# A change to a kernel

A Trainium2 kernel in Tile for eight cores. Each change is traced through the code before it is run; then its result is given, and at the end why.

## The inputs

From the reference program:

~~~python
kernel_name = 'mk_conv_attn_hybrid_d2_conv_nchw128_340f67'
~~~

The reference program's inputs, by name, type and shape, before any split over the cores:

~~~text
x: bfloat16 [8, 128, 64, 64]
L0_conv_W_in: bfloat16 [128, 512]
L0_conv_conv_w: bfloat16 [256, 2]
L0_conv_conv_b: bfloat16 [256]
L0_conv_W_x: bfloat16 [256, 40]
L0_conv_W_dt: bfloat16 [8, 256]
L0_conv_b_dt: bfloat16 [256]
L0_conv_A_log: bfloat16 [256, 16]
L0_conv_D: bfloat16 [256]
L0_conv_W_out: bfloat16 [256, 128]
L0_conv_gn_gamma: bfloat16 [128]
L0_conv_gn_beta: bfloat16 [128]
L1_attn_W1: bfloat16 [256, 16]
L1_attn_b1: bfloat16 [16]
L1_attn_w2: bfloat16 [16, 1]
L1_attn_b2: bfloat16 [1]
L1_ffn_gate_w: bfloat16 [64, 128]
L1_ffn_gate_b: bfloat16 [64]
L1_ffn_weight1: bfloat16 [64, 129, 512]
L1_ffn_weight2: bfloat16 [64, 513, 128]
~~~

## The kernel

This version passes the check below. Parts that the changes do not touch are left out, as marked.

~~~python
import numpy as np
import concourse.bass as bass
import concourse.tile as tile
from concourse import mybir
from concourse.kernels.custom_comms.mesh import (
    tile_mesh_allgather_device,
    tile_mesh_alltoall_device,
)
BF = mybir.dt.bfloat16
F32 = mybir.dt.float32
ALU = mybir.AluOpType
AF = mybir.ActivationFunctionType
GROUPS8 = [list(range(8))]
L = 4096
LN2_50 = 34.657359027997264
# ... lines 16 to 22 left out
def _tables():
    ident = np.eye(128, dtype=np.float32)
    upper = np.triu(np.ones((128, 128), np.float32), 1)
    grp = np.kron(np.eye(4), np.ones((32, 32))).astype(np.float32) / (32.0 * L)
# ... lines 27 to 31 left out
    return ident, upper, grp, signs
class _Act:
# ... lines 34 to 38 left out
    def _after(self, ins, first):
        info = mybir.DependencyInfo(mybir.DependencyClass.NoSync, mybir.DependencyReason.DATA)
        self.tc.add_manual_dep(ins.ins, first.ins.name, info, reason="act table order")
    def activation(self, *args, **kw):
        i = self.sc.activation(*args, **kw)
        if self.load is not None:
            self._after(i, self.load)
        self.since.append(i)
        return i
    def table(self, name):
        load = self.sc.preload_act_table_set(name)
        for i in self.since:
            self._after(load, i)
        if self.load is not None and not self.since:
            self._after(load, self.load)
        self.load, self.since = load, []
def kernel(tc: tile.TileContext, ins: dict, outs: list) -> None:
    nc = tc.nc
    V, G, T = nc.vector, nc.gpsimd, nc.tensor
    S = _Act(tc)
    out = outs[0]
    ident_np, upper_np, grp_np, signs_np = _tables()
    ident_d = nc.inline_tensor(ident_np, name="ident_tab")
    upper_d = nc.inline_tensor(upper_np, name="upper_tab")
    grp_d = nc.inline_tensor(grp_np, name="grp_tab")
    signs_d = nc.inline_tensor(signs_np, name="signs_tab")
    bc_dram = nc.dram_tensor("bc_scratch", [32, 2, 2048], BF)
    with tc.tile_pool(name="outer", bufs=1) as op:
        xt = op.tile([128, L + 2], BF, name="xt")
        o_sb = op.tile([128, L], F32, name="o_sb")
        ident = op.tile([128, 128], F32, name="ident")
        identb = op.tile([128, 128], BF, name="identb")
        upper = op.tile([128, 128], BF, name="upper")
        grp = op.tile([128, 128], F32, name="grp")
# ... lines 73 to 78 stand in the diff
            nc.sync.dma_start(out=xt[:, 2 + 1024 * i : 2 + 1024 * (i + 1)], in_=xin[:, 1024 * i : 1024 * (i + 1)])
        S.dma_start(out=ident[:], in_=ident_d[:, :])
        S.dma_start(out=grp[:], in_=grp_d[:, :])
        G.dma_start(out=identb[:], in_=ident_d[:, :])
        G.dma_start(out=upper[:], in_=upper_d[:, :])
        V.memset(ones16[:], 1.0)
        def col(ap):
            return ap.rearrange("(p o) -> p o", o=1)
        with (
            tc.tile_pool(name="mam", bufs=1) as mp,
            tc.tile_pool(name="mw", bufs=2) as mw,
            tc.tile_pool(name="mw3", bufs=3) as mw3,
            tc.tile_pool(name="bcp", bufs=5) as bcp,
            tc.tile_pool(name="tmpp", bufs=1) as tmpp,
        ):
# ... lines 94 to 109 left out
            S.dma_start(out=win[:], in_=ins["L0_conv_W_in"][:, :])
            S.dma_start(out=cw[:], in_=ins["L0_conv_conv_w"].rearrange("d k -> (d k)").rearrange("(o f) -> o f", o=1).partition_broadcast(128))
            S.dma_start(out=wx[:], in_=ins["L0_conv_W_x"].rearrange("(h p) n -> p h n", p=128))
            S.dma_start(out=wdt[:], in_=ins["L0_conv_W_dt"][:, :])
            S.dma_start(out=wout[:], in_=ins["L0_conv_W_out"].rearrange("(h p) n -> p h n", p=128))
            S.dma_start(out=alogb[:], in_=ins["L0_conv_A_log"].rearrange("(h p) n -> p h n", p=128))
            for i, k in enumerate(("L0_conv_conv_b", "L0_conv_b_dt", "L0_conv_D")):
                for h in range(2):
                    G.dma_start(out=smallb[:, 2 * i + h : 2 * i + h + 1], in_=col(ins[k][128 * h : 128 * (h + 1)]))
            G.dma_start(out=smallb[:, 6:7], in_=col(ins["L0_conv_gn_gamma"][:]))
            G.dma_start(out=smallb[:, 7:8], in_=col(ins["L0_conv_gn_beta"][:]))
            V.tensor_copy(small[:], smallb[:])
            V.tensor_copy(gam[:], small[:, 6:8])
            bdt30 = mp.tile([128, 2], F32, name="bdt30")
            c30 = mp.tile([128, 1], F32, name="c30")
            V.tensor_scalar(bdt30[:], small[:, 2:4], -1.0, 30.0, op0=ALU.mult, op1=ALU.add)
            V.memset(c30[:], 30.0)
            cwv = cw[:].rearrange("p (d k) -> p d k", k=2)
            V.tensor_tensor(w0[:], win[:, 0:256], cwv[:, :, 0], op=ALU.mult)
            V.tensor_tensor(w1[:], win[:, 0:256], cwv[:, :, 1], op=ALU.mult)
            for h in range(2):
# ... lines 131 to 136 stand in the diff
                    for p in range(2):
                        for h in range(2):
                            ps = pps.tile([128, 1024], F32, name="pj")
                            for q in range(2):
                                ks = slice(1024 * half + 512 * q, 1024 * half + 512 * (q + 1))
                                pv = prv[:, ks, 1] if p == 0 else cur[:, ks, 0]
                                T.matmul(ps[:, 512 * q : 512 * q + 512], w1[:, 128 * h : 128 * h + 128], cur[:, ks, p], start=True, stop=False)
                                T.matmul(ps[:, 512 * q : 512 * q + 512], w0[:, 128 * h : 128 * h + 128], pv, start=False, stop=True)
                            S.activation(xh[:, h, p, 1024 * half : 1024 * half + 1024], ps[:], AF.Silu, bias=small[:, h : h + 1])
                    for p in range(2):
                        ps = pps.tile([128, 1024], F32, name="pj")
                        for q in range(2):
                            ks = slice(1024 * half + 512 * q, 1024 * half + 512 * (q + 1))
                            for h in range(2):
                                T.matmul(ps[0:40, 512 * q : 512 * q + 512], wx[:, h, :], xh[:, h, p, ks], start=(h == 0), stop=(h == 1))
                        V.tensor_copy(xd[:, p, 1024 * half : 1024 * half + 1024], ps[0:40, :])
                    hs = slice(1024 * half, 1024 * half + 1024)
                    nc.sync.dma_start(out=bc_dram[:, :, hs], in_=xd[8:40, :, hs])
                for p in range(2):
                    for h in range(2):
                        for half in range(2):
                            ps = pps.tile([128, 1024], F32, name="pj")
                            for q in range(2):
# ... lines 160 to 165 stand in the diff
            with (
                tc.tile_pool(name="psq", bufs=4, space=bass.MemoryType.PSUM) as psq,
                tc.tile_pool(name="psy", bufs=1, space=bass.MemoryType.PSUM) as psy,
            ):
                ch = {}
                it = {}
                def bcast(ap):
                    return ap.unsqueeze(1).to_broadcast([128, 2, 512])
                def prep_mm(c, h, p):
                    d = ch.setdefault(c, {})
                    ks = slice(512 * c, 512 * c + 512)
# ... lines 177 to 184 left out
                    T.matmul(ps[:], wdt[:, 128 * h : 128 * h + 128], xd[0:8, p, ks], start=True, stop=True)
                    S.activation(d["dt"][:, h, p, :], ps[:], AF.Identity, bias=small[:, 2 + h : 3 + h])
                    S.activation(tmp[:, p, :], ps[:], AF.Relu, scale=-1.0, bias=bdt30[:, h : h + 1])
                def prep_act(c, h):
                    tmp = ch[c]["tmp"]
                    S.activation(tmp[:], tmp[:], AF.Exp, scale=-1.0, bias=c30[:])
                    S.activation(tmp[:], tmp[:], AF.Ln, bias=1.0)
                def prep_dt(c, h):
                    d = ch[c]
                    ks = slice(512 * c, 512 * c + 512)
                    V.tensor_tensor(d["dt"][:, h, :, :], d["dt"][:, h, :, :], d["tmp"][:], op=ALU.max)
                    G.tensor_tensor(d["u"][:, h, :, :], d["dt"][:, h, :, :], xh[:, h, :, ks], op=ALU.mult)
                    G.tensor_tensor(d["dts"][:, h, :], d["dt"][:, h, 0, :], d["dt"][:, h, 1, :], op=ALU.add)
                def prep_cb1(c):
                    d = ch[c]
                    ks = slice(512 * c, 512 * c + 512)
# ... lines 201 to 204 left out
                    G.tensor_tensor(cbp[:], bc16[:, 0, :], bc16[:, 1, :], op=ALU.mult)
                def prep_cb2(c):
                    d = ch[c]
                    ps = psq.tile([128, 512], F32, name="q")
                    T.matmul(ps[:], ones16[:], d["cbp"][:], start=True, stop=True)
                    d["wcb"] = wcb = mw.tile([128, 2, 512], BF, name="wcb")
                    for h in range(2):
                        V.tensor_tensor(wcb[:, h, :], ps[:], d["u"][:, h, 0, :], op=ALU.mult)
# ... lines 213 to 225 left out
                def load(i):
                    c, n = divmod(i, 16)
                    ks = slice(512 * c, 512 * c + 512)
                    d = it[i] = {}
                    d["bc"] = bc = bcp.tile([128, 2, 2, 512], BF, name="bc")
                    for z in range(2):
                        nc.sync.dma_start(out=bc[:, z, :, :], in_=bc_dram[16 * z + n : 16 * z + n + 1, :, ks].partition_broadcast(128))
                def exps(i):
# ... lines 234 to 237 left out
                    for h in range(2):
                        S.activation(d["a"][:, h, :, :], k["dt"][:, h, :, :], AF.Exp, scale=aneg[:, h, n : n + 1])
                        S.activation(d["P"][:, h, :], k["dts"][:, h, :], AF.Exp, scale=aneg[:, h, n : n + 1])
                def b_even(i):
                    d, k = it[i], ch[i // 16]
                    d["be"] = mw3.tile([128, 2, 512], BF, name="be")
                    V.tensor_tensor(d["be"][:], k["u"][:, :, 0, :], bcast(d["bc"][:, 0, 0, :]), op=ALU.mult)
                def b_odd(i):
                    d, k = it[i], ch[i // 16]
                    d["bo"] = mw3.tile([128, 2, 512], BF, name="bo")
                    G.tensor_tensor(d["bo"][:], k["u"][:, :, 1, :], bcast(d["bc"][:, 0, 1, :]), op=ALU.mult)
# ... lines 249 to 279 left out
                def ge_op(i):
                    d = it[i]
                    d["ge"] = mw.tile([128, 2, 512], BF, name="ge")
                    V.tensor_tensor(d["ge"][:], d["ca"][:], d["H"][:, :, 0:512], op=ALU.mult)
                def go_op(i):
                    d = it[i]
                    d["go"] = mw.tile([128, 2, 512], BF, name="go")
                    G.tensor_tensor(d["go"][:], d["H"][:, :, 1:513], bcast(d["bc"][:, 1, 1, :]), op=ALU.mult)
                def y_mm(i):
                    c, n = divmod(i, 16)
                    ks = slice(512 * c, 512 * c + 512)
                    d, k = it[i], ch[c]
                    if n == 0:
                        k["ye"] = psy.tile([128, 2, 512], F32, name="ye")
                        k["yo"] = psy.tile([128, 2, 512], F32, name="yo")
                        for h in range(2):
                            T.matmul(k["ye"][:, h, :], diagd[:, h, :], xh[:, h, 0, ks], start=True, stop=False)
                            T.matmul(k["ye"][:, h, :], identb[:], k["wcb"][:, h, :], start=False, stop=False)
                            T.matmul(k["yo"][:, h, :], diagd[:, h, :], xh[:, h, 1, ks], start=True, stop=False)
                    for h in range(2):
                        T.matmul(k["ye"][:, h, :], identb[:], d["ge"][:, h, :], start=False, stop=(n == 15))
                    for h in range(2):
                        T.matmul(k["yo"][:, h, :], identb[:], d["go"][:, h, :], start=False, stop=(n == 15))
                    del it[i]
                def gate(c):
                    k = ch[c]
                    ks = slice(512 * c, 512 * c + 512)
                    k["yg"] = mw.tile([128, 2, 2, 512], BF, name="yg")
                    V.tensor_tensor(k["yg"][:, :, 0, :], k["ye"][:], sz[:, :, 0, ks], op=ALU.mult)
                    V.tensor_tensor(k["yg"][:, :, 1, :], k["yo"][:], sz[:, :, 1, ks], op=ALU.mult)
                def proj(c, p):
                    k = ch[c]
                    ps = psq.tile([128, 512], F32, name="q")
                    for h in range(2):
                        T.matmul(ps[:], wout[:, h, :], k["yg"][:, h, p, :], start=(h == 0), stop=(h == 1))
                    ov = o_sb[:, 1024 * c : 1024 * c + 1024].rearrange("c (k p) -> c p k", p=2)
                    j = 2 * c + p
                    S.activation(ov[:, p, :], ps[:], AF.Identity, accum_out=gstat[:, 0, j : j + 1])
                    sq = mw.tile([128, 512], BF, name="sq")
                    S.activation(sq[:], ps[:], AF.Square, accum_out=gstat[:, 1, j : j + 1])
# ... lines 320 to 323 left out
                E = mybir.EngineType
                with tc.manual_schedule(engines={E.PE, E.DVE, E.Pool, E.Activation}):
# ... lines 326 to 334 left out
                    for i in range(64):
# ... lines 336 to 356 left out
                        if i + 2 < 64:
                            b_even(i + 2)
                        if i > 0:
                            y_mm(i - 1)
                        if n == 2 and c > 0:
                            proj(c - 1, 0)
                        if n == 3 and c > 0:
                            proj(c - 1, 1)
                        if 4 <= n <= 13 and pieces:
                            pieces.pop(0)()
                    y_mm(63)
# ... lines 368 to 387 stand in the diff
                tc.tile_pool(name="aps1", bufs=1, space=bass.MemoryType.PSUM) as nps,
# ... lines 389 to 456 stand in the diff
                        V.bn_aggr(mv[:, k, 0:2], st6[:, k, :])
                    V.tensor_scalar(mv[:, :, 2], mv[:, :, 1], 1e-5, None, op0=ALU.add)
                def rstd(mv):
# ... lines 460 to 467 stand in the diff
                    V.tensor_copy(ttok[:, 4 * c : 4 * c + 4, :], ps[:])
                def f_stat(c):
                    d = fe[c]
                    d["mv"] = aw.tile([128, 4, 4], F32, name="mv")
                    stats(ttok[:, 4 * c : 4 * c + 4, :], d["mv"])
                def f_rstd(c):
                    rstd(fe[c]["mv"])
                def f_xln(c):
                    mv = fe[c]["mv"]
# ... lines 477 to 517 stand in the diff
                    for k in range(4):
# ... lines 519 to 676 stand in the diff
                first = True
                for e in range(8):
                    for hc in range(4):
                        hs = slice(128 * hc, 128 * hc + 128)
                        T.matmul(ph[:, e, hc, :], fw1[:, e, hs], pool_r[:, :, e], start=first, stop=False, skip_group_check=True)
# ... lines 682 to 688 stand in the diff
                for e in range(8):
                    for hc in range(4):
                        T.matmul(po[:, :, e], fw2[:, e, hc, :], hT[:, e, hc, :], start=first, stop=False, skip_group_check=True)
                        first = False
                    T.matmul(po[:, :, e], fw2b[:, e, :], ones[:], start=False, stop=True, skip_group_check=True)
                o_s = fp.tile([128, 8, 8], BF, name="o_s")
                o_r = fp.tile([128, 8, 8], BF, name="o_r")
                V.tensor_copy(o_s[:], po[:])
                tile_mesh_alltoall_device(tc, o_r[:], o_s[:], replica_groups=GROUPS8)
                psb = fps.tile([64, 128], BF, name="pt")
                T.transpose(psb[:], o_r[:].rearrange("p a b -> p (a b)"), identb[:])
                oe = fp.tile([64, 128], BF, name="oe")
                V.tensor_copy(oe[:], psb[:])
                fin = fp.tile([128, L], BF, name="fin")
                every = fp.tile([128, 8, L], BF, name="every")
                for c in range(8):
                    cs = slice(512 * c, 512 * c + 512)
                    ps = fps.tile([128, 512], F32, name="pf")
                    T.matmul(ps[:], oe[:], psel[:, cs], start=True, stop=True)
                    V.tensor_tensor(fin[:, cs], ps[:], o_sb[:, cs], op=ALU.add)
                tile_mesh_allgather_device(tc, every[:], fin[:], "R p f -> S p R f", replica_groups=GROUPS8)
# ... lines 710 to 712 left out
~~~

## The check

Each version is built for the chip and then run in the instruction-level simulator with its race detector on. The run must end, and the outputs must be finite and agree with the reference within bounds. A version can fail by a data race, a semaphore race, a deadlock, NaN or inf, wrong values, a read of memory that it has not written, or a refusal by the build. The simulator fills memory that was never written with NaN and refuses most reads of bytes that still belong to an earlier tile. Tile gives a tile its slot at its first write; tiles of one tag take their slots in the order in which the code first writes them, while other ready work may be reordered; a deadlock over slots is found when the kernel is built.

## Change 1, to the kernel above

~~~diff
--- before.py
+++ after.py
@@ -73,6 +73,18 @@
         ones16 = op.tile([16, 128], BF, name="ones16")
         gam = op.tile([128, 2], F32, name="gam")
         gstat = op.tile([128, 2, 8], F32, name="gstat")
+        w1t = op.tile([128, 2, 16], BF, name="w1t")
+        w2b = op.tile([16, 1], BF, name="w2b")
+        b1b = op.tile([16, 1], BF, name="b1b")
+        b1f = op.tile([16, 1], F32, name="b1f")
+        b2b = op.tile([128, 1], BF, name="b2b")
+        b2f = op.tile([128, 1], F32, name="b2f")
+        gbb = op.tile([64, 1], BF, name="gbb")
+        gb = op.tile([64, 1], F32, name="gb")
+        gwb = op.tile([64, 128], BF, name="gwb")
+        gwt = op.tile([128, 64], BF, name="gwt")
+        sgn = op.tile([16, 512], BF, name="sgn")
+        coef = op.tile([128, 4], F32, name="coef")
         xin = ins["x"].rearrange("b c h w -> (b c) (h w)")
         V.memset(xt[:, 0:2], 0.0)
         for i in range(4):
@@ -131,6 +143,13 @@
                 V.tensor_scalar(diagd[:, h, :], identb[:], small[:, 4 + h : 5 + h], None, op0=ALU.mult)
             cur = xt[:, 2 : 2 + L].rearrange("c (k p) -> c k p", p=2)
             prv = xt[:, 0:L].rearrange("c (k p) -> c k p", p=2)
+            G.dma_start(out=sgn[:], in_=signs_d[:, :])
+            nc.sync.dma_start(out=w1t[:], in_=ins["L1_attn_W1"].rearrange("(z p) a -> p z a", p=128))
+            nc.sync.dma_start(out=w2b[:], in_=ins["L1_attn_w2"][:, :])
+            nc.sync.dma_start(out=b1b[:], in_=col(ins["L1_attn_b1"][:]))
+            nc.sync.dma_start(out=b2b[:], in_=col(ins["L1_attn_b2"][:]).partition_broadcast(128))
+            nc.sync.dma_start(out=gwb[:], in_=ins["L1_ffn_gate_w"][:, :])
+            nc.sync.dma_start(out=gbb[:], in_=col(ins["L1_ffn_gate_b"][:]))
             S.table("silu_and_others")
             with tc.tile_pool(name="pps", bufs=4, space=bass.MemoryType.PSUM) as pps:
                 for half in range(2):
@@ -160,6 +179,16 @@
                                 ks = slice(1024 * half + 512 * q, 1024 * half + 512 * (q + 1))
                                 T.matmul(ps[:, 512 * q : 512 * q + 512], win[:, 256 + 128 * h : 384 + 128 * h], cur[:, ks, p], start=True, stop=True)
                             S.activation(sz[:, h, p, 1024 * half : 1024 * half + 1024], ps[:], AF.Silu)
+                V.tensor_copy(b1f[:], b1b[:])
+                V.tensor_copy(b2f[:], b2b[:])
+                V.tensor_copy(gb[:], gbb[:])
+                ps = pps.tile([128, 1024], F32, name="pj")
+                for i in range(4):
+                    T.matmul(ps[:, i : i + 1], sgn[:, 128 * i : 128 * i + 128], w2b[:], start=(i == 0), stop=(i == 3), skip_group_check=True)
+                V.tensor_copy(coef[:], ps[:, 0:4])
+                psb = pps.tile([128, 2048], BF, name="pj")
+                T.transpose(psb[:, 0:64], gwb[:], identb[0:64, 0:64])
+                V.tensor_copy(gwt[:], psb[:, 0:64])
             S.table("natural_log_exp_and_others")
             S.activation(aneg[:], alogb[:], AF.Exp)
             V.tensor_scalar(aneg[:], aneg[:], -1.0, None, op0=ALU.mult)
@@ -368,20 +397,19 @@
                     gate(3)
                     proj(3, 0)
                     proj(3, 1)
-        with (
-            tc.tile_pool(name="att", bufs=1) as ap,
-            tc.tile_pool(name="tailp", bufs=1) as tp,
-        ):
+        with tc.tile_pool(name="tailp", bufs=1) as tp:
             lg = tp.tile([64, L], F32, name="lg")
+            cand = tp.tile([64, 64], F32, name="cand")
+            ncm = tp.tile([64, 8], F32, name="ncm")
+            csum = tp.tile([64, 8], F32, name="csum")
             xln2 = tp.tile([128, 32, 128], BF, name="xln2")
-            gwt = tp.tile([128, 64], F32, name="gwt")
-            gb = tp.tile([64, 1], F32, name="gb")
             fw1 = tp.tile([128, 8, 512], BF, name="fw1")
             fw1b = tp.tile([1, 8, 512], BF, name="fw1b")
             fw2 = tp.tile([128, 8, 4, 128], BF, name="fw2")
             fw2b = tp.tile([1, 8, 128], BF, name="fw2b")
             with (
                 tc.tile_pool(name="attb", bufs=1) as bp,
+                tc.tile_pool(name="aw1", bufs=1) as aw1,
                 tc.tile_pool(name="aw", bufs=2) as aw,
                 tc.tile_pool(name="aw3", bufs=3) as aw3,
                 tc.tile_pool(name="aps", bufs=3, space=bass.MemoryType.PSUM) as dps,
@@ -389,68 +417,43 @@
             ):
                 gs = bp.tile([128, 2], F32, name="gs")
                 gsc = bp.tile([128, 8], F32, name="gsc")
-                w1t = bp.tile([128, 2, 16], BF, name="w1t")
-                w2b = bp.tile([16, 1], BF, name="w2b")
-                b1b = bp.tile([16, 1], BF, name="b1b")
-                b1f = bp.tile([16, 1], F32, name="b1f")
-                b2b = bp.tile([128, 1], BF, name="b2b")
-                b2f = bp.tile([128, 1], F32, name="b2f")
-                gbb = bp.tile([64, 1], BF, name="gbb")
-                gwb = bp.tile([64, 128], BF, name="gwb")
-                sgn = bp.tile([16, 512], BF, name="sgn")
-                coef = bp.tile([128, 4], F32, name="coef")
                 Vt = bp.tile([128, 4, L], BF, name="Vt")
                 xln = bp.tile([128, 32, 130], BF, name="xln")
                 ttok = bp.tile([128, 32, 128], F32, name="ttok")
-                G.dma_start(out=sgn[:], in_=signs_d[:, :])
-                nc.sync.dma_start(out=w1t[:], in_=ins["L1_attn_W1"].rearrange("(z p) a -> p z a", p=128))
-                nc.sync.dma_start(out=w2b[:], in_=ins["L1_attn_w2"][:, :])
-                nc.sync.dma_start(out=b1b[:], in_=col(ins["L1_attn_b1"][:]))
-                nc.sync.dma_start(out=b2b[:], in_=col(ins["L1_attn_b2"][:]).partition_broadcast(128))
-                nc.sync.dma_start(out=gwb[:], in_=ins["L1_ffn_gate_w"][:, :])
-                nc.sync.dma_start(out=gbb[:], in_=col(ins["L1_ffn_gate_b"][:]))
                 nc.sync.dma_start(out=fw1[:], in_=ins["L1_ffn_weight1"][:, 0:128, :].rearrange("e d h -> d e h"))
                 nc.sync.dma_start(out=fw1b[:], in_=ins["L1_ffn_weight1"][:, 128:129, :].rearrange("e o h -> o e h"))
                 for e in range(8):
                     nc.sync.dma_start(out=fw2[:, e, :, :], in_=ins["L1_ffn_weight2"][e, 0:512, :].rearrange("(c p) o -> p c o", p=128))
                 nc.sync.dma_start(out=fw2b[:], in_=ins["L1_ffn_weight2"][:, 512:513, :].rearrange("e z o -> z e o"))
-                V.tensor_copy(b1f[:], b1b[:])
-                V.tensor_copy(b2f[:], b2b[:])
-                V.tensor_copy(gb[:], gbb[:])
                 G.memset(xln[:, :, 128:129], 1.0)
-                ps = nps.tile([128, 2, 512], F32, name="av")
-                for i in range(4):
-                    T.matmul(ps[:, 0, i : i + 1], sgn[:, 128 * i : 128 * i + 128], w2b[:], start=(i == 0), stop=(i == 3), skip_group_check=True)
-                V.tensor_copy(coef[:], ps[:, 0, 0:4])
-                psb = nps.tile([128, 512], BF, name="x")
-                T.transpose(psb[:, 0:64], gwb[:], identb[0:64, 0:64])
-                V.tensor_copy(gwt[:], psb[:, 0:64])
-                S.table("natural_log_exp_and_others")
                 V.tensor_reduce(gs[:], gstat[:, :, 0:8], axis=mybir.AxisListType.X, op=ALU.add)
-                ps = nps.tile([128, 2, 512], F32, name="av")
-                T.matmul(ps[:, 0, 0:2], grp[:], gs[:], start=True, stop=True)
-                V.tensor_copy(gsc[:, 0:2], ps[:, 0, 0:2])
+                ps = nps.tile([128, 512], F32, name="x")
+                T.matmul(ps[:, 0:2], grp[:], gs[:], start=True, stop=True)
+                V.tensor_copy(gsc[:, 0:2], ps[:, 0:2])
                 V.tensor_tensor(gsc[:, 2:3], gsc[:, 0:1], gsc[:, 0:1], op=ALU.mult)
                 V.tensor_tensor(gsc[:, 3:4], gsc[:, 1:2], gsc[:, 2:3], op=ALU.subtract)
                 V.tensor_scalar(gsc[:, 3:4], gsc[:, 3:4], 1e-5, None, op0=ALU.add)
                 S.activation(gsc[:, 4:5], gsc[:, 3:4], AF.Ln)
                 S.activation(gsc[:, 4:5], gsc[:, 4:5], AF.Exp, scale=-0.5)
+                S.table("silu_and_others")
                 V.tensor_tensor(gsc[:, 5:6], gsc[:, 4:5], gam[:, 0:1], op=ALU.mult)
                 V.tensor_tensor(gsc[:, 6:7], gsc[:, 0:1], gsc[:, 5:6], op=ALU.mult)
                 V.tensor_tensor(gsc[:, 7:8], gam[:, 1:2], gsc[:, 6:7], op=ALU.subtract)
-                S.table("silu_and_others")
-                for i in range(4):
-                    cs = slice(1024 * i, 1024 * i + 1024)
+                for i in range(8):
+                    cs = slice(512 * i, 512 * i + 512)
                     S.activation(o_sb[:, cs], o_sb[:, cs], AF.Silu, scale=gsc[:, 5:6], bias=gsc[:, 7:8])
                 for i in range(8):
                     cs = slice(512 * i, 512 * i + 512)
-                    (G if i % 2 else V).tensor_tensor(o_sb[:, cs], o_sb[:, cs], xt[:, 2 + 512 * i : 514 + 512 * i], op=ALU.add)
+                    (V if i < 2 else G).tensor_tensor(o_sb[:, cs], o_sb[:, cs], xt[:, 2 + 512 * i : 514 + 512 * i], op=ALU.add)
                 S.table("natural_log_exp_and_others")
-                lnb = bp.tile([128, 1], F32, name="lnb")
-                V.memset(lnb[:], -LN2_50)
                 fe, tl, un = {}, {}, {}
+                early = [True]
+                def scratch(shape, dt):
+                    if early[0]:
+                        return dps.tile(shape, dt, name="d")
+                    return nps.tile(shape, dt, name="x")
                 def stats(src, mv):
-                    st6 = aw.tile([128, 4, 6], F32, name="st6")
+                    st6 = aw1.tile([128, 4, 6], F32, name="st6")
                     for k in range(4):
                         V.bn_stats(st6[:, k, :], src[:, k, :])
                     for k in range(4):
@@ -460,8 +463,8 @@
                     S.activation(mv[:, :, 2], mv[:, :, 2], AF.Ln)
                     S.activation(mv[:, :, 2], mv[:, :, 2], AF.Exp, scale=-0.5)
                 def f_tok(c):
-                    d = fe[c] = {}
-                    ps = nps.tile([128, 4, 128], F32, name="x")
+                    fe[c] = {}
+                    ps = scratch([128, 4, 128], F32)
                     for k in range(4):
                         t0 = 512 * c + 128 * k
                         T.transpose(ps[:, k, :], o_sb[:, t0 : t0 + 128], ident[:])
@@ -477,41 +480,43 @@
                     for k in range(4):
                         V.tensor_scalar(xln[:, 4 * c + k, 0:128], ttok[:, 4 * c + k, :], mv[:, k, 0:1], mv[:, k, 2:3], op0=ALU.subtract, op1=ALU.mult)
                 def f_tr(c):
-                    psb = nps.tile([128, 512], BF, name="x")
+                    psb = scratch([128, 512], BF)
                     for k in range(4):
                         T.transpose(psb[:, 128 * k : 128 * k + 128], xln[:, 4 * c + k, 0:128], identb[:])
                     fe[c]["xlt"] = aw.tile([128, 512], BF, name="xlt")
                     V.tensor_copy(fe[c]["xlt"][:], psb[:])
                 def f_fg(c, z):
                     d = fe[c]
-                    ps = nps.tile([128, 512], F32, name="x")
+                    ps = scratch([128, 512], F32)
                     T.matmul(ps[0:16, :], w1t[:, z, :], d["xlt"][:], start=True, stop=True)
                     if z == 0:
-                        d["fg"] = aw.tile([16, 2, 512], BF, name="fg")
-                        V.tensor_scalar(d["fg"][:, 0, :], ps[0:16, :], b1f[:], None, op0=ALU.add)
-                        d["U"] = aw.tile([128, 4, 512], BF, name="U")
-                        d["UN"] = aw.tile([128, 4, 512], BF, name="UN")
+                        d["f"] = aw.tile([16, 512], BF, name="f")
+                        V.tensor_scalar(d["f"][:], ps[0:16, :], b1f[:], None, op0=ALU.add)
+                        d["U"] = aw3.tile([128, 4, 512], BF, name="U")
+                        d["UN"] = aw3.tile([128, 4, 512], BF, name="UN")
                     else:
-                        V.tensor_copy(d["fg"][:, 1, :], ps[0:16, :])
+                        d["g"] = aw.tile([16, 512], BF, name="g")
+                        V.tensor_copy(d["g"][:], ps[0:16, :])
                 def f_uv(c, z, i):
                     d = fe[c]
-                    ps = nps.tile([128, 512], F32, name="x")
-                    T.matmul(ps[:], sgn[:, 128 * i : 128 * i + 128], d["fg"][:, z, :], start=True, stop=True)
+                    ps = scratch([128, 512], F32)
+                    T.matmul(ps[:], sgn[:, 128 * i : 128 * i + 128], (d["g"] if z else d["f"])[:], start=True, stop=True)
                     if z == 0:
                         S.activation(d["U"][:, i, :], ps[:], AF.Exp)
                         V.tensor_scalar(d["UN"][:, i, :], d["U"][:, i, :], coef[:, i : i + 1], None, op0=ALU.mult)
                     else:
                         S.activation(Vt[:, i, 512 * c : 512 * c + 512], ps[:], AF.Exp)
                 def feat_pieces(c):
-                    fs = [lambda: f_tok(c), lambda: f_stat(c), lambda: f_rstd(c), lambda: f_xln(c), lambda: f_tr(c), lambda: f_fg(c, 0), lambda: f_fg(c, 1)]
-                    for z in range(2):
+                    fs = [lambda: f_tok(c), lambda: f_stat(c), lambda: f_rstd(c), lambda: f_xln(c), lambda: f_tr(c)]
+                    for z in (1, 0):
+                        fs.append(lambda z=z: f_fg(c, z))
                         for i in range(4):
                             fs.append(lambda z=z, i=i: f_uv(c, z, i))
                     return fs
                 def t_t2(c):
                     d = tl[c] = {}
                     av = un[c]["av"]
-                    rec = aw.tile([128, 4], F32, name="rec")
+                    rec = aw1.tile([128, 4], F32, name="rec")
                     V.tensor_scalar(rec[:], av[:, :, 128], 1e-10, None, op0=ALU.add)
                     V.reciprocal(rec[:], rec[:])
                     d["t2"] = t2 = aw.tile([128, 4, 128], F32, name="t2")
@@ -519,158 +524,220 @@
                         V.scalar_tensor_tensor(t2[:, k, :], av[:, k, 0:128], rec[:, k : k + 1], ttok[:, 4 * c + k, :], op0=ALU.mult, op1=ALU.add)
                 def t_stat(c):
                     d = tl[c]
-                    d["mv"] = aw.tile([128, 4, 4], F32, name="mv2")
+                    d["mv"] = aw1.tile([128, 4, 4], F32, name="mv2")
                     stats(d["t2"][:], d["mv"])
                 def t_rstd(c):
                     rstd(tl[c]["mv"])
                 def t_xf(c):
                     d = tl[c]
                     mv = d["mv"]
-                    d["xf"] = xf = aw.tile([128, 4, 128], F32, name="xf")
+                    xf = aw1.tile([128, 4, 128], F32, name="xf")
                     for k in range(4):
                         V.tensor_scalar(xf[:, k, :], d["t2"][:, k, :], mv[:, k, 0:1], mv[:, k, 2:3], op0=ALU.subtract, op1=ALU.mult)
-                    G.tensor_copy(xln2[:, 4 * c : 4 * c + 4, :], xf[:])
+                    hi = xln2[:, 4 * c : 4 * c + 4, :]
+                    d["lo"] = lo_ = aw1.tile([128, 4, 128], BF, name="lo")
+                    G.tensor_copy(hi, xf[:])
+                    G.tensor_tensor(lo_[:], xf[:], hi, op=ALU.subtract)
                 def t_tr(c):
                     d = tl[c]
-                    ps = nps.tile([128, 4, 128], F32, name="x")
-                    for k in range(4):
-                        T.transpose(ps[:, k, :], d["xf"][:, k, :], ident[:])
-                    d["xft"] = aw.tile([128, 512], F32, name="xft")
-                    V.tensor_copy(d["xft"][:], ps[:].rearrange("p a b -> p (a b)"))
+                    ps = scratch([128, 2, 4, 128], BF)
+                    for k in range(4):
+                        T.transpose(ps[:, 0, k, :], xln2[:, 4 * c + k, :], identb[:])
+                    for k in range(4):
+                        T.transpose(ps[:, 1, k, :], d["lo"][:, k, :], identb[:])
+                    d["xt"] = aw1.tile([128, 2, 512], BF, name="xt2")
+                    V.tensor_copy(d["xt"][:], ps[:].rearrange("p z a b -> p z (a b)"))
                 def t_lg(c):
-                    ps = nps.tile([128, 512], F32, name="x")
-                    T.matmul(ps[0:64, :], gwt[:], tl[c]["xft"][:], start=True, stop=True)
-                    V.tensor_scalar(lg[:, 512 * c : 512 * c + 512], ps[0:64, :], gb[:], None, op0=ALU.add)
+                    d = tl[c]
+                    cs = slice(512 * c, 512 * c + 512)
+                    ps = scratch([128, 512], F32)
+                    for z in range(2):
+                        T.matmul(ps[0:64, :], gwt[:], d["xt"][:, z, :], start=(z == 0), stop=(z == 1))
+                    V.tensor_scalar(lg[:, cs], ps[0:64, :], gb[:], None, op0=ALU.add)
+                    V.max(cand[:, 8 * c : 8 * c + 8], lg[:, cs])
+                    V.tensor_scalar(ncm[:, c : c + 1], cand[:, 8 * c : 8 * c + 1], -1.0, None, op0=ALU.mult)
+                def t_ex(c):
+                    cs = slice(512 * c, 512 * c + 512)
+                    junk = aw1.tile([64, 512], BF, name="junk")
+                    S.activation(junk[:], lg[:, cs], AF.Exp, bias=ncm[:, c : c + 1], accum_out=csum[:, c : c + 1])
                 def t_t2t(c):
                     d = tl[c]
-                    ps = nps.tile([128, 4, 128], F32, name="x")
+                    ps = scratch([128, 4, 128], F32)
                     for k in range(4):
                         T.transpose(ps[:, k, :], d["t2"][:, k, :], ident[:])
                     V.tensor_copy(o_sb[:, 512 * c : 512 * c + 512], ps[:].rearrange("p a b -> p (a b)"))
                 def tail_pieces(c):
-                    return [lambda f=f: f(c) for f in (t_stat, t_rstd, t_xf, t_tr, t_lg, t_t2t)]
-                units = [(c, jb) for c in range(8) for jb in range(4 * c + 4)]
-                def lo(u):
-                    c, jb = units[u]
-                    return 128 * max(0, jb - 4 * c)
-                def sc_d(u):
-                    c, jb = units[u]
-                    i0, js, U = lo(u), slice(128 * jb, 128 * jb + 128), fe[c]["U"]
-                    w = un[u, 0] = {}
-                    w["d"] = []
-                    for g in range(2):
-                        d = dps.tile([128, 512], F32, name="d")
-                        w["d"].append(d)
-                        for hf in range(2):
-                            i = 2 * g + hf
-                            T.matmul(d[:, i0:512], Vt[:, i, js], U[:, i, i0:512], start=(hf == 0), stop=(hf == 1))
-                def sc_n(u):
-                    c, jb = units[u]
-                    i0, js, UN = lo(u), slice(128 * jb, 128 * jb + 128), fe[c]["UN"]
-                    w = un[u, 0]
-                    w["n"] = []
+                    return [lambda f=f: f(c) for f in (t_stat, t_rstd, t_xf, t_t2t, t_tr, t_lg, t_ex)]
+                pairs = [(c, j) for c in range(8) for j in range(2 * c + 2)]
+                npair = len(pairs)
+                def lo(k):
+                    c, j = pairs[k]
+                    return 128 * max(0, 2 * j - 4 * c)
+                def prod(dst, k, y, g, key):
+                    c, j = pairs[k]
+                    i0, jb, U = lo(k), 2 * j + y, fe[c][key]
+                    for hf in range(2):
+                        i = 2 * g + hf
+                        T.matmul(dst[:, i0:512], Vt[:, i, 128 * jb : 128 * jb + 128], U[:, i, i0:512], start=(hf == 0), stop=(hf == 1))
+                def sc_d(k, yg):
+                    w = un.setdefault((k, 0), {"d": [], "n": []})
+                    d = dps.tile([128, 512], F32, name="d")
+                    w["d"].append(d)
+                    prod(d, k, yg // 2, yg % 2, "U")
+                def sc_n(k, y):
+                    w = un[k, 0]
                     for g in range(2):
                         d = nps.tile([128, 512], F32, name=f"n{g}")
                         w["n"].append(d)
-                        for hf in range(2):
-                            i = 2 * g + hf
-                            T.matmul(d[:, i0:512], Vt[:, i, js], UN[:, i, i0:512], start=(hf == 0), stop=(hf == 1))
-                def act_r(u):
-                    w, i0 = un[u, 0], lo(u)
-                    lnd = aw.tile([128, 2, 512], F32, name="lnd")
+                        prod(d, k, y, g, "UN")
+                def act_r(k):
+                    w, i0 = un[k, 0], lo(k)
+                    lnd = aw1.tile([128, 4, 512], F32, name="lnd")
+                    for yg in range(4):
+                        S.activation(lnd[:, yg, i0:512], w["d"][yg][:, i0:512], AF.Ln, scale=float(2.0**-50))
+                    w["R"] = aw.tile([128, 4, 512], BF, name="R")
+                    S.activation(w["R"][:, :, i0:512], lnd[:, :, i0:512], AF.Exp, scale=-1.0)
+                    w["T"] = aw.tile([128, 4, 512], BF, name="Tt")
+                def dve_t(k, y):
+                    w, i0 = un[k, 0], lo(k)
                     for g in range(2):
-                        S.activation(lnd[:, g, i0:512], w["d"][g][:, i0:512], AF.Ln, scale=float(2.0**-50))
-                    w["R"] = aw3.tile([128, 2, 512], BF, name="R")
-                    S.activation(w["R"][:, :, i0:512], lnd[:, :, i0:512], AF.Exp, scale=-1.0, bias=lnb[:, 0:1])
-                def dve_t(u):
-                    w, i0 = un[u, 0], lo(u)
-                    Tt = aw3.tile([128, 2, 512], BF, name="Tt")
-                    for g in range(2):
-                        V.tensor_tensor(Tt[:, g, i0:512], w["n"][g][:, i0:512], w["R"][:, g, i0:512], op=ALU.mult)
-                    w["s"] = aw3.tile([128, 512], BF, name="s")
-                    G.tensor_tensor(w["s"][:, i0:512], Tt[:, 0, i0:512], Tt[:, 1, i0:512], op=ALU.add)
-                def act_e(u):
-                    c, jb = units[u]
-                    w, i0 = un[u, 0], lo(u)
-                    w["e"] = e = aw3.tile([128, 512], BF, name="e")
-                    S.activation(e[:, i0:512], w["s"][:, i0:512], AF.Exp, bias=b2f[:])
-                    if jb >= 4 * c:
-                        G.tensor_tensor(e[:, i0 : i0 + 128], e[:, i0 : i0 + 128], upper[:], op=ALU.mult)
-                def av_mm(u):
-                    c, jb = units[u]
-                    if jb == 0:
+                        yg = 2 * y + g
+                        V.tensor_tensor(w["T"][:, yg, i0:512], w["n"][yg][:, i0:512], w["R"][:, yg, i0:512], op=ALU.mult)
+                def pool_s(k):
+                    w, i0 = un[k, 0], lo(k)
+                    w["s"] = aw.tile([128, 2, 512], BF, name="s")
+                    tv = w["T"][:].rearrange("p (y g) n -> p y g n", g=2)
+                    G.tensor_tensor(w["s"][:, :, i0:512], tv[:, :, 0, i0:512], tv[:, :, 1, i0:512], op=ALU.add)
+                def act_e(k):
+                    c, j = pairs[k]
+                    w, i0 = un[k, 0], lo(k)
+                    w["e"] = e = aw.tile([128, 2, 512], BF, name="e")
+                    S.activation(e[:, :, i0:512], w["s"][:, :, i0:512], AF.Exp, scale=float(2.0**-50), bias=b2f[:])
+                    for y in range(2):
+                        m0 = 128 * (2 * j + y - 4 * c)
+                        if m0 >= 0:
+                            G.tensor_tensor(e[:, y, m0 : m0 + 128], e[:, y, m0 : m0 + 128], upper[:], op=ALU.mult)
+                def av_mm(k):
+                    c, j = pairs[k]
+                    if j == 0:
                         un[c] = {"av": nps.tile([128, 4, 256], F32, name="av")}
-                    av, e = un[c]["av"], un[u, 0]["e"]
-                    for sb in range(max(0, jb - 4 * c), 4):
-                        T.matmul(av[:, sb, 0:129], e[:, 128 * sb : 128 * sb + 128], xln[:, jb, 0:129], start=(jb == 0 and sb % 2 == 0), stop=(jb == 4 * c + sb), skip_group_check=True)
-                    if jb == 4 * c + 3:
+                    av, e = un[c]["av"], un[k, 0]["e"]
+                    for y in range(2):
+                        jb = 2 * j + y
+                        for sb in range(max(0, jb - 4 * c), 4):
+                            T.matmul(av[:, sb, 0:129], e[:, y, 128 * sb : 128 * sb + 128], xln[:, jb, 0:129], start=(jb == 0 and sb % 2 == 0), stop=(jb == 4 * c + sb), skip_group_check=True)
+                    del un[k, 0]
+                    if j == 2 * c + 1:
                         t_t2(c)
-                        todo.extend(tail_pieces(c))
-                todo = []
-                for f in feat_pieces(0):
-                    f()
+                        tails.extend(tail_pieces(c))
+                tails = []
+                feats = {c: feat_pieces(c) for c in range(8)}
                 E = mybir.EngineType
                 with tc.manual_schedule(engines={E.PE, E.DVE, E.Pool, E.Activation}):
-                    nu = len(units)
-                    sc_d(0)
-                    for u in range(nu + 3):
-                        if u < nu:
-                            c, jb = units[u]
-                            if jb == 0 and c < 7:
-                                fts = feat_pieces(c + 1)
-                                left = 4 * c + 3
-                            need = u + 1 < nu and units[u + 1][1] == 0
-                            k = len(fts) if left <= 1 else -(-len(fts) // left)
-                            for _ in range(k):
-                                fts.pop(0)()
-                            left -= 1
-                            if todo:
-                                todo.pop(0)()
-                            if u + 1 < nu:
-                                sc_d(u + 1)
-                            sc_n(u)
-                            act_r(u)
-                            dve_t(u)
-                        elif todo:
-                            todo.pop(0)()
-                        if 0 <= u - 2 < nu:
-                            act_e(u - 2)
-                        if 0 <= u - 3 < nu:
-                            av_mm(u - 3)
-                    while todo:
-                        todo.pop(0)()
+                    f0, f1 = feats.pop(0), feats.pop(1)
+                    for i in range(len(f0) + 3):
+                        if i < len(f0):
+                            f0[i]()
+                        if i >= 3:
+                            f1[i - 3]()
+                    for yg in range(3):
+                        sc_d(0, yg)
+                    sc_d(0, 3)
+                    early[0] = False
+                    for k in range(npair + 2):
+                        live = k < npair
+                        take = []
+                        if live:
+                            c, j = pairs[k]
+                            need, ahead = 0, 0
+                            for c2 in range(c + 1, min(c + 3, 8)):
+                                ahead += len(feats.get(c2, []))
+                                steps = c2 * (c2 + 1) - k - 1
+                                need = max(need, ahead if steps <= 0 else -(-ahead // steps))
+                            avail = [f for c2 in (c + 1, c + 2) for f in [feats.get(c2, [])] if f]
+                            def next_feat():
+                                while avail and not avail[0]:
+                                    avail.pop(0)
+                                return avail[0].pop(0) if avail else None
+                            for _ in range(need):
+                                take.append(next_feat())
+                            for _ in range(2 if len(tails) > 8 else 1):
+                                if tails:
+                                    take.append(tails.pop(0))
+                            while len(take) < 2 and tails:
+                                take.append(tails.pop(0))
+                            while len(take) < 2 and any(avail):
+                                take.append(next_feat())
+                        else:
+                            take, tails[:] = tails[:], []
+                        half = len(take) // 2 if len(take) > 2 else 1
+                        if live:
+                            act_r(k)
+                            sc_n(k, 0)
+                            if k + 1 < npair and pairs[k + 1][1] != 0:
+                                sc_d(k + 1, 0)
+                                sc_d(k + 1, 1)
+                            dve_t(k, 0)
+                        for f in take[:half]:
+                            f()
+                        if live and k + 1 < npair:
+                            if pairs[k + 1][1] == 0:
+                                for f in take[half:]:
+                                    f()
+                                take = []
+                                sc_d(k + 1, 0)
+                                sc_d(k + 1, 1)
+                            sc_d(k + 1, 2)
+                        if 0 <= k - 1 < npair:
+                            act_e(k - 1)
+                        for f in take[half:]:
+                            f()
+                        if k >= 2:
+                            av_mm(k - 2)
+                        if live:
+                            sc_n(k, 1)
+                            if k + 1 < npair:
+                                sc_d(k + 1, 3)
+                            dve_t(k, 1)
+                            pool_s(k)
+                    early[0] = True
+                    while tails:
+                        tails.pop(0)()
             with (
                 tc.tile_pool(name="ffn", bufs=1) as fp,
+                tc.tile_pool(name="ffw", bufs=2) as fw,
                 tc.tile_pool(name="fps", bufs=2, space=bass.MemoryType.PSUM) as fps,
             ):
                 top = fp.tile([64, 8], F32, name="top")
-                nmax = fp.tile([64, 1], F32, name="nmax")
-                ssum = fp.tile([64, 1], F32, name="ssum")
-                E = fp.tile([64, L], F32, name="E")
-                E2 = fp.tile([64, L], F32, name="E2")
+                gm = fp.tile([64, 4], F32, name="gm")
+                sc8 = fp.tile([64, 8], F32, name="sc8")
                 psel = fp.tile([64, L], BF, name="psel")
                 pselT = fp.tile([128, 32, 64], BF, name="pselT")
-                V.max(top[:], lg[:])
-                V.tensor_scalar(nmax[:], top[:, 0:1], -1.0, None, op0=ALU.mult)
-                S.activation(E[:], lg[:], AF.Exp, bias=nmax[:], accum_out=ssum[:])
-                S.activation(top[:], top[:], AF.Exp, bias=nmax[:])
-                V.match_replace(E2[:], top[:], E[:], 0.0)
-                V.tensor_tensor(E[:], E[:], E2[:], op=ALU.subtract)
-                V.reciprocal(ssum[:], ssum[:])
-                V.tensor_scalar(psel[:], E[:], ssum[:], None, op0=ALU.mult)
-                for g in range(4):
-                    psb = fps.tile([128, 8, 64], BF, name="pt")
-                    for k in range(8):
-                        b = 8 * g + k
+                V.max(top[:], cand[:])
+                V.tensor_scalar(gm[:, 0:1], top[:, 0:1], -1.0, None, op0=ALU.mult)
+                S.activation(sc8[:], ncm[:], AF.Exp, scale=-1.0, bias=gm[:, 0:1])
+                V.tensor_tensor(sc8[:], sc8[:], csum[:], op=ALU.mult)
+                V.tensor_reduce(gm[:, 1:2], sc8[:], axis=mybir.AxisListType.X, op=ALU.add)
+                S.activation(gm[:, 2:3], gm[:, 1:2], AF.Ln)
+                V.tensor_tensor(gm[:, 3:4], gm[:, 0:1], gm[:, 2:3], op=ALU.subtract)
+                pp = fps.tile([128, 64], F32, name="pp")
+                for c in range(8):
+                    cs = slice(512 * c, 512 * c + 512)
+                    pc = fw.tile([64, 512], BF, name="pc")
+                    S.activation(pc[:], lg[:, cs], AF.Exp, bias=gm[:, 3:4])
+                    V.scalar_tensor_tensor(psel[:, cs], lg[:, cs], top[:, 7:8], pc[:], op0=ALU.is_ge, op1=ALU.mult)
+                    psb = fps.tile([128, 4, 64], BF, name="pt")
+                    for k in range(4):
+                        b = 4 * c + k
                         T.transpose(psb[:, k, :], psel[:, 128 * b : 128 * b + 128], identb[0:64, 0:64])
-                    V.tensor_copy(pselT[:, 8 * g : 8 * g + 8, :], psb[:])
-                pp = fps.tile([128, 64], F32, name="pp")
-                for b in range(32):
-                    T.matmul(pp[:], xln2[:, b, :], pselT[:, b, :], start=(b == 0), stop=(b == 31))
-                pool_s = fp.tile([128, 8, 8], BF, name="pool_s")
+                    V.tensor_copy(pselT[:, 4 * c : 4 * c + 4, :], psb[:])
+                    for b in range(4 * c, 4 * c + 4):
+                        T.matmul(pp[:], xln2[:, b, :], pselT[:, b, :], start=(b == 0), stop=(b == 31))
+                S.table("gelu_and_others")
+                pool_s_ = fp.tile([128, 8, 8], BF, name="pool_s")
                 pool_r = fp.tile([128, 8, 8], BF, name="pool_r")
-                V.tensor_copy(pool_s[:].rearrange("p a b -> p (a b)"), pp[:])
-                tile_mesh_alltoall_device(tc, pool_r[:], pool_s[:], replica_groups=GROUPS8)
+                V.tensor_copy(pool_s_[:].rearrange("p a b -> p (a b)"), pp[:])
+                tile_mesh_alltoall_device(tc, pool_r[:], pool_s_[:], replica_groups=GROUPS8)
                 ones = fp.tile([1, 8], BF, name="ones")
                 V.memset(ones[:], 1.0)
                 ph = fps.tile([128, 8, 4, 8], F32, name="pp")
@@ -682,7 +749,6 @@
                         first = False
                         T.matmul(ph[:, e, hc, :], fw1b[:, e, hs], ones[:], start=False, stop=True, skip_group_check=True)
                 hT = fp.tile([128, 8, 4, 8], BF, name="hT")
-                S.table("gelu_and_others")
                 S.activation(hT[:], ph[:], AF.Gelu)
                 po = fps.tile([128, 8, 8], F32, name="pp")
                 first = True
~~~

### Trace

1. Hunks in order.
 - Outer pool: twelve small tiles (`w1t` to `coef`) move here; `gwt` becomes BF.
 - Mamba setup: the loads of `sgn`, `w1t`, `w2b`, `b1b`, `b2b`, `gwb`, `gbb` move here.
 - End of the `pps` block: casts, `coef` matmuls and the `gwt` transpose on tag `pj`.
 - Tail pools: `att` is dropped; `cand`, `ncm`, `csum` and pool `aw1` are added.
 - Attention setup: one table call goes; SiLU runs in eight pieces; `lnb` goes.
 - Features: `scratch` picks PSUM tag `d` or `x`; `fg` splits into `f` and `g`; U and UN get three slots.
 - Tail: hi/lo BF split, per-chunk top-8 and sums.
 - Main loop: pairs of key blocks, new interleave.
 - FFN: softmax from chunk statistics, `gelu_and_others` loaded earlier.

2. Moved setup. `sgn` is written by `G.dma_start`, the others by `nc.sync.dma_start`, all in code before `V.tensor_copy(b1f[:], b1b[:])` and the `coef` matmuls. `pj` is [128,1024] F32 = 4096 B, and `psb` [128,2048] BF is also 4096 B, so four buffers remain eight banks. The transpose takes [64,128] BF into [128,64] BF. The four `coef` columns share a bank: `start` only at i=0 clears the bits, and later columns overwrite, by the PSUM rule in the Trainium skill's page on PSUM. Names match at every later read.

3. PSUM in attention: `d` 3×1 bank, `x` 1, `n0` 1, `n1` 1, `av` 4×256×4 = 4096 B = 2. The sum is 8. The t_tr scratch is 2·4·128·2 = 2048 B, one bank. FFN: `pp`, `pt`, `pf` at two each give 6.

4. SBUF in attention, bytes per partition, padded to 32.
 - Outer: 8224+16384+512+256+256+512+256+32+64 = 26496; new tiles 64+7·32+256+128+1024+32 = 1728; 28224.
 - tailp: 16384+256+32+32+4·8192+2048 = 51520.
 - attb: 64+32768+8320+16384 = 57536.
 - aw1: 96+32+64+2048+1024+2048+1024+8192 = 14528.
 - aw: 2·(64+1024+1024+1024+2048+4096+4096+2048+2048) = 34944.
 - aw3: 3·8192 = 24576.
 Total 211328. The Trainium skill's page on SBUF gives about 208 KiB, leaving about 1,500 B. It fits, narrowly. The Mamba-phase growth is 1728 B; its total cannot be formed because tile lines are left out.

5. Can three `d` slots hold four D products per pair? `sc_d(0, 3)` is issued before the loop and needs the slot of `sc_d(0, 0)`, whose only reader is the first Ln of `act_r(0)`, later in code. That Ln needs only its own product and earlier ACT work. PE waits, ACT advances, and the slot frees. The old code had the same shape of forward wait: `sc_d(u + 1)` came before `act_r(u)` with three slots for four tiles.

6. Steady trip k. `sc_d(k+1,0)`, `(k+1,1)`, `(k+1,2)` need the slots of (k,1), (k,2), (k,3), released by `act_r(k)`, which precedes them. `sc_d(k+1,3)` waits for the first Ln of `act_r(k+1)`. ACT work before that Ln is `act_e(k-1)` and pieces whose PE products are issued ahead of `sc_d(k+1,3)`. `sc_n(k,1)` needs `n0`/`n1` from `dve_t(k,0)`, whose R(k) comes from `act_r(k)`; its fourth Ln needs `sc_d(k,3)`, issued one trip earlier. `lnd` has one slot, freed by Exp(k) ahead of Ln(k+1). No cycle appears.

7. Other slots. e(k) at trip k+1 needs e(k-2), read by `av_mm(k-2)` at trip k. s(k) needs s(k-2), read by `act_e(k-2)` at k-1. R and `Tt` are consumed in their own trip. `av(c+1)` is first written after `t_t2(c)` is issued.

8. Are features ready at a chunk border? Chunk c starts at k = c(c+1). On its predecessor's last pair steps = 0, so `need` takes all remaining pieces. There, `take[half:]` is run before `sc_d(k + 1, 0)`. At k=0, chunk 1 is already built; chunk 2's 15 pieces over 5 steps give 3. U/UN live at most for c, c+1, c+2: U(c+2) is written only during chunk c, after the last `sc_n` of chunk c-1. Three slots suffice. Order `(1, 0)` sets `g` before Vt and `f` before U.

9. Early phase: f0 and f1 run three pieces apart; each piece reads its `d` scratch itself, and `mv`, `xlt`, `f`, `g` have two slots. `early[0]` becomes False after `sc_d(0, 3)`, so loop pieces use `x` and cannot break the D rotation.

10. Tail queue: could `t2` (two slots) block? t_t2(0) comes at k=3, t_t2(1) at k=7, t_t2(2) at k=13. At least one tail piece leaves per trip, so `t_t2t(0)`, the fourth, is issued by k=7. Later chunks are longer. The last chunk's tails come at k=73 and are drained afterwards on `d`, whose readers are all issued. Pieces run in chunk order, so single-slot `mv2`, `xf`, `lo`, `xt2`, `junk` do not overlap.

11. Arithmetic of the scale: R = exp(-ln(D·2^-50)) = 2^50/D, T = N·R, s carries 2^50, and `act_e` applies `scale=float(2.0**-50)`. BF has the exponent range; removing `lnb` is balanced.

12. Masks: for pair (c,j), i0 comes from the even block. The odd diagonal block computes 128 extra columns from written U, but `av_mm` starts at sb = jb-4c and skips them. `upper` is applied at m0 for each y≥0 offset. `start` at jb=0, sb even clears each `av` bank once. Every read column is ≥ i0.

13. Tail values: logits use hi plus lo against `gwt`, whose source was BF already; about 16 bits survive, a small shift that could matter only for a near tie at rank eight. `V.max` leaves the chunk maximum in column 0. Z = Σ csum·exp(cm−M); pc = exp(lg−M−lnZ); `is_ge` against `top[:, 7:8]` keeps eight. Operands are SBUF, and GpSimd touches no PSUM in any new line.

14. Tables: Ln/Exp for `gsc` now rely on the load made before `aneg`. No printed line switches the set after that; the left-out loop lines are not guessed at. The SiLU load, the reload and the Gelu load follow their predecessors through `since`. The FFN Ln and Exps precede `S.table("gelu_and_others")`.

15. Weighing: no certain fault was found. The riskiest new access is the fourth D product in a three-slot rotation, closed by the first Ln of `act_r`, which needs nothing later on PE. Residual risk lies in the margin of about 1,500 B, the unseen Mamba-phase space and rank-eight ties. The forecast is a pass.

Verdict before the run: it passes the check (chance of passing: 82 in 100).

### Result

The version passed the check.

## Why change 1 passed

A near version deadlocked:

~~~text
concourse.bass_interp.DeadlockException: Deadlock detected!
Tile t2_3580 (needed by I-3581, InstTensorScalarPtr from kernel.py::524) is waiting for a slot of tag 't2' (without tag= or offset=, a tile's tag is its name) of pool 'aw1' (bufs=1); all of that tag's slots are held by t2_3312.
Tile n0_3606 (needed by I-3607, InstMatmult from kernel.py::581) is waiting for a slot of tag 'n0' (without tag= or offset=, a tile's tag is its name) of pool 'aps1' (bufs=1); all of that tag's slots are held by n0_3585.
If the tiles on a line above must be live at the same time, raise bufs= for their tag or give some of them another tag.
[cut]
~~~

From that version to this one (the hunks that bear on the fault; one other is left out):

~~~diff
--- before.py
+++ after.py
@@ -520,5 +520,5 @@
                     V.tensor_scalar(rec[:], av[:, :, 128], 1e-10, None, op0=ALU.add)
                     V.reciprocal(rec[:], rec[:])
-                    d["t2"] = t2 = aw1.tile([128, 4, 128], F32, name="t2")
+                    d["t2"] = t2 = aw.tile([128, 4, 128], F32, name="t2")
                     for k in range(4):
                         V.scalar_tensor_tensor(t2[:, k, :], av[:, k, 0:128], rec[:, k : k + 1], ttok[:, 4 * c + k, :], op0=ALU.mult, op1=ALU.add)
@@ -650,16 +650,23 @@
                         if live:
                             c, j = pairs[k]
-                            nf = feats.get(c + 1, [])
-                            steps = 2 * c + 2 - j - 1
-                            need = len(nf) if steps <= 0 else -(-len(nf) // steps)
+                            need, ahead = 0, 0
+                            for c2 in range(c + 1, min(c + 3, 8)):
+                                ahead += len(feats.get(c2, []))
+                                steps = c2 * (c2 + 1) - k - 1
+                                need = max(need, ahead if steps <= 0 else -(-ahead // steps))
+                            avail = [f for c2 in (c + 1, c + 2) for f in [feats.get(c2, [])] if f]
+                            def next_feat():
+                                while avail and not avail[0]:
+                                    avail.pop(0)
+                                return avail[0].pop(0) if avail else None
                             for _ in range(need):
-                                take.append(nf.pop(0))
+                                take.append(next_feat())
+                            for _ in range(2 if len(tails) > 8 else 1):
+                                if tails:
+                                    take.append(tails.pop(0))
                             while len(take) < 2 and tails:
                                 take.append(tails.pop(0))
-                            nf2 = feats.get(c + 2, []) if j >= 3 else []
-                            while len(take) < 2 and nf:
-                                take.append(nf.pop(0))
-                            while len(take) < 2 and nf2:
-                                take.append(nf2.pop(0))
+                            while len(take) < 2 and any(avail):
+                                take.append(next_feat())
                         else:
                             take, tails[:] = tails[:], []
~~~

The place most likely to break is the `t2` rotation. `t_t2(c)` runs inside `av_mm`, and the fourth queued tail piece, `t_t2t(c)`, is the tile's last reader. An engine's order is fixed under `tc.manual_schedule`, so a VectorE reader queued behind the next `t_t2`, such as `t_xf(c)`, cannot free the slot it needs; `t_t2t(c)` itself reads on TensorE.

In the near version `t2` had one slot, and tails were taken only `while len(take) < 2 and tails`. Chunk 0's tails appear at the end of trip 3. Trip 4 needed 5 feature pieces and took no tail. Trip 5 took two, `t_stat` and `t_rstd`. Trips 6 and 7 needed 3 each and took none. At trip 7 `t_t2(1)` asked for the slot while `t_xf(0)` and `t_t2t(0)` were still queued. That matches `t2_3580` waiting on `t2_3312`; the chunk numbers are likely, not printed. The message also has `n0_3606` waiting on `n0_3585`, whose reader, likely `dve_t(7, 1)`, stands behind that `t_t2` on VectorE.

Here `for _ in range(2 if len(tails) > 8 else 1)` takes a tail each trip whatever `need` is. `t_t2t(0)` is issued at trip 7, before `av_mm(5)`, and `aw` gives `t2` two slots, so chunk 0's tile must be free only at trip 13. Either edit alone was not run. The rule comes from the code and the message.

On a chip. No chip run of this version is shown, and a pass in the simulator leaves that open.

The trace in hindsight. The forecast was right. Step 10 decided it: `t_t2` at trips 3, 7 and 13, two slots, and `t_t2t(0)` issued by trip 7 all recount correctly. One clause is false: step 8 says that U(c+2) is written only during chunk c, but at three pieces per trip chunk 2's first U piece is issued at trip 3, in chunk 1. Its conclusion stands, since no such write comes before chunk c begins, so three slots suffice. The 211328 B total and the margin of about 1,500 B also recount.

Step 15 ranks the `d` rotation as riskiest, while the near run failed on `t2`; step 10 had already closed that risk. The pass settles the doubts about Mamba-phase space and near ties at rank eight for these inputs. Step 14 left the table state in the unseen loop lines open, and step 4 left the Mamba total unformed.

To carry over. When work is queued as pieces and drained beside a pipelined loop in a manual schedule, count by trip when the last reader of each rotating tile is issued, and compare it with the trip that first writes the tile needing its slot, including trips where other mandatory pieces fill the quota.
